# A change to a kernel

A Trainium2 kernel in raw Bass. Each change is traced through the code before it is run; then its result is given, and at the end why.

## The inputs

From the reference program:

~~~python
kernel_name = 'mk_adaln_d1_jaxref_r8_2581e8'
~~~

The reference program's inputs, by name, type and shape:

~~~text
L0_attn_x: float32 [16, 512, 128]
L0_attn_Wq: float32 [128, 128]
L0_attn_bq: float32 [128]
L0_attn_Wk: float32 [128, 128]
L0_attn_bk: float32 [128]
L0_attn_Wv: float32 [128, 128]
L0_attn_bv: float32 [128]
L0_attn_Wo: float32 [128, 128]
L0_attn_bo: float32 [128]
L0_attn_ln_g: float32 [128]
L0_attn_ln_b: float32 [128]
L0_ffn_router_w: float32 [128, 8]
L0_ffn_w_in: float32 [8, 128, 128]
L0_ffn_b_in: float32 [8, 128]
L0_ffn_w_out: float32 [8, 128, 128]
L0_ffn_b_out: float32 [8, 128]
L0_c: float32 [16, 128]
L0_wmod: float32 [128, 768]
~~~

## The kernel

This version passes the check below. Parts that the changes do not touch are left out, as marked.

~~~python
from contextlib import ExitStack
import concourse.bass as bass
from concourse import mybir
F32 = mybir.dt.float32
F32R = mybir.dt.float32r
ALU = mybir.AluOpType
ACT = mybir.ActivationFunctionType
AX = mybir.AxisListType
P = 128
LN_EPS = 1e-5
# ... lines 11 to 22 stand in the diff
    with ExitStack() as ctx:
        def sb(name, shape, dt=F32):
            return ctx.enter_context(nc.sbuf_tensor(name, shape, dt))
        def sem(name):
            return ctx.enter_context(nc.semaphore(name))
# ... lines 28 to 38 left out
        NROW = NE + 3
        rows = sb("rows", [NROW, P])
        cols = sb("cols", [P, NROW])
# ... lines 42 to 50 left out
        win_hi = sb("win_hi", [P, NE, P], F32R)
        win_lo = sb("win_lo", [P, NE, P], F32R)
        wout = sb("wout", [P, NE, P])
# ... lines 54 to 61 stand in the diff
        wmod_sb = sb("wmod_sb", [P, NMOD, P])
        modT = sb("modT", [P, NB, 5])
        gsign_b = sb("gsign_b", [P, NB])
        gabs_b = sb("gabs_b", [P, NB])
        gsign_a = sb("gsign_a", [NB, P])
        gabs_a = sb("gabs_a", [NB, P])
        ga_rows = sb("ga_rows", [NB, 2, P])
        lnb_bc = sb("lnb_bc", [P, NB])
        attn_const = sb("attn_const", [NB, P])
        gates = sb("gates", [P, NB, 2, P])
        x_all = sb("x_all", [P, NB, T, P])
# ... lines 73 to 94 left out
        qT = sb("qT", [P, NTOK])
        v_sb = sb("v_sb", [P, T, P])
# ... lines 97 to 100 left out
        s3 = sb("s3", [P, P])
        outT = sb("outT", [P, NTOK])
        sq = sb("sq", [P, NTOK])
        wog = sb("wog", [P, P])
        ve_o = sb("ve_o", [P, T])
        rstd_o = sb("rstd_o", [P, T])
        st2 = sb("st2", [P, T, 6])
        mv2 = sb("mv2", [P, T, 2])
# ... lines 109 to 115 stand in the diff
        lg = sb("lg", [P, T, NE])
        top = sb("top", [P, T, 8])
        top2 = sb("top2", [P, T, 8])
        lg_cut = sb("lg_cut", [P, T, NE])
        lshift = sb("lshift", [P, T, NE])
        elg = sb("elg", [P, T, NE])
        esum = sb("esum", [P, T])
# ... lines 123 to 170 stand in the diff
        block = ctx.enter_context(nc.Block())
# ... lines 172 to 197 stand in the diff
            pool.memset(top2[:, :, :], 3.0e38).then_inc(s["const_set"], 1)
            pool.wait_ge(s["const_set"], 1)
            pool.affine_select(out=ident[:, :], in_=ident[:, :], compare_op=ALU.not_equal, fill=1.0, base=0,
                               pattern=[[-1, P]], channel_multiplier=1).then_inc(s["const_ready"], 1)
            pool.wait_ge(s["const_set"], 2)
# ... lines 203 to 223 stand in the diff
                pool.tensor_tensor(wog[:, :], wo_gain[:, :], gates[:, n, 0, :], ALU.mult).then_inc(s["wog_ready"], 1)
            def q_norm(n):
                pool.wait_ge(s["qinv_ready"], n + 1)
                pool.tensor_tensor(qn[:, :, :], eq[:, :, :], qinv[:, :].unsqueeze(2).to_broadcast([P, T * HEADS, HEAD_DIM]),
                                   ALU.mult).then_inc(s["qn_ready"], 1)
            def rstd_O(n):
                pool.wait_ge(s["veo_done"], n + 1)
                pool.tensor_tensor(rstd_o[:, :], ve_o[:, :], neg_half[:, :], ALU.pow).then_inc(s["rstdo_ready"], 1)
            def rstd_B(n):
# ... lines 233 to 257 stand in the diff
            la, lb = s["loads_a"], s["loads_b"]
            act.dma_start(c_sb[:, :], c).then_inc(la, DMA)
            act.dma_start(wmod_sb[:, :, :], wmod.rearrange("k (j c) -> k j c", j=NMOD)).then_inc(la, DMA)
            for j, wt in enumerate((Wq, Wv, Wk, Wo)):
                act.dma_start(w_nat[:, j, :], wt).then_inc(la, DMA)
            act.dma_start(rows[0:NE, :], b_in).then_inc(la, DMA)
            for j, r in enumerate((bk, ln_g, ln_b)):
                act.dma_start(rows[NE + j:NE + j + 1, :], r.rearrange("(a n) -> a n", a=1)).then_inc(la, DMA)
            act.dma_start(bo_bc[:, :], bo.rearrange("(a n) -> a n", a=1).to_broadcast([NB, P])).then_inc(la, DMA)
            act.dma_start(bv_mask[:, :], bv.rearrange("(a n) -> a n", a=1).to_broadcast([P, P])).then_inc(la, DMA)
# ... lines 268 to 282 left out
            def h_evac(n):
                act.wait_ge(s["hT_done"], n + 1)
                act.wait_ge(s["modA_ready"], n + 1)
                act.activation(h[:, :], pA[:, :], ACT.Identity, bias=modA[:, 1:2], scale=modA[:, 0:1]).then_inc(s["h_ready"], 1)
                act.activation(h_hi[:, :], pA[:, :], ACT.Identity, bias=modA[:, 1:2], scale=modA[:, 0:1]).then_inc(s["hhi_ready"], 1)
            def h2_evac(n, par):
                act.wait_ge(s["h2T_done"], n + 1)
                act.wait_ge(s["modB_ready"], n + 1)
                act.activation(h2[:, :], pB[:, :], ACT.Identity, bias=modB[:, par, 1:2], scale=modB[:, par, 0:1]).then_inc(s["h2_ready"], 1)
                act.activation(h2_hi[:, par, :], pB[:, :], ACT.Identity, bias=modB[:, par, 1:2], scale=modB[:, par, 0:1]).then_inc(s["h2hi_ready"], 1)
            def exp_k(n):
                act.wait_ge(s["kshift_ready"], n + 1)
                act.activation(ekT[:, :], pA[:, :], ACT.Exp, bias=kshift[:, 0:1], accum_out=ksum[:, :]).then_inc(s["ek_exp"], 1)
            def exp_q(n):
                act.wait_ge(s["qs_ready"], n + 1)
                act.activation(eq[:, :, :], qs[:, :, :], ACT.Exp).then_inc(s["eq_ready"], 1)
# ... lines 299 to 301 left out
            def ek_evac(n):
                act.wait_ge(s["ekT_done"], n + 1)
                act.activation(ek[:, :, :].rearrange("p t c -> p (t c)"), pA[:, :], ACT.Copy).then_inc(s["ek_ready"], 1)
# ... lines 305 to 359 stand in the diff
            mm = pe.matmul
            pe.wait_ge(s["const_ready"], 1)
            pe.wait_ge(s["loads_a"], DMA * LOADS_A)
            for j in range(4):
                pe.transpose(pQT[:, j * P:(j + 1) * P], w_nat[:, j, :], ident[:, :]).then_inc(s["tr_w"], 1)
            pe.transpose(pA[:, 0:NROW], rows[:, :], ident[0:NROW, 0:NROW]).then_inc(s["tr_small"], 1)
            pe.wait_ge(s["silu_ready"], 1)
            pe.transpose(pH[:, 0, 0:NB], silu_c[:, :], ident[0:NB, 0:NB]).then_inc(s["tr_small"], 1)
            pe.wait_ge(s["cols_ready"], 3)
            for i, j in enumerate((1, 0, 4, 3, 5)):
                mm(pB[:, i * NB:(i + 1) * NB], wmod_sb[:, j, :], silu_cT[:, :], start=True, stop=True)
# ... lines 371 to 380 stand in the diff
            def kT(n):
                pe.wait_ge(s["hlo_ready"], n + 1)
                mm(pA[:, :], wk_hi[:, :], h_hi[:, :], start=True, stop=False)
# ... lines 384 to 390 stand in the diff
                    o = pQV[:, t, :, :].rearrange("p a c -> p (a c)")
                    ts = slice(t * P, (t + 1) * P)
                    mm(o, h_hi[:, ts], hi, start=True, stop=False)
                    mm(o, h_hi[:, ts], lo, start=False, stop=False)
                    mm(pQV[:, t, 0, :], bq_ones[:, :], bq_pad[:, :], start=False, stop=False)
                    i = mm(o, h_lo[:, ts], hi, start=False, stop=True)
                i.then_inc(s["qv_done"], 1)
            def ek_back(n):
                pe.wait_ge(s["ek_exp"], n + 1)
                for t in range(T):
                    i = pe.transpose(pA[:, t * P:(t + 1) * P], ekT[:, t * P:(t + 1) * P], ident[:, :])
                i.then_inc(s["ekT_done"], 1)
            def q_turn(n):
                pe.wait_ge(s["v_ready"], n + 1)
                pe.wait_ge(s["qn_ready"], n + 1)
                qf = qn[:, :, :].rearrange("p a d -> p (a d)")
                for t in range(T):
                    i = pe.transpose(pQT[:, t * P:(t + 1) * P], qf[:, t * P:(t + 1) * P], ident[:, :])
                i.then_inc(s["qT_done"], 1)
# ... lines 410 to 424 stand in the diff
            def project(n):
# ... lines 426 to 436 stand in the diff
                i.then_inc(s["h2T_done"], 1)
            def logits(n):
                pe.wait_ge(s["h2hi_ready"], n + 1)
                for t in range(T):
                    i = mm(pB[:, t * NE:(t + 1) * NE], h2[:, t * P:(t + 1) * P], rw[:, :], start=True, stop=True)
# ... lines 442 to 447 stand in the diff
            def hidden(b, par, e):
                if e == 0:
                    pe.wait_ge(s["h2lo_ready"], b + 1)
                w(pe, "gelu_done", NE * b + e - 1)
                o = pH[:, e % 2, :]
# ... lines 453 to 534 stand in the diff
            dve.memset(bq_pad[:, :].bitcast(F32), 0.0)
            dve.memset(bq_ones32[:, :], 0.0)
            dve.memset(bout_hi[:, :].bitcast(F32), 0.0)
            dve.memset(bout_lo[:, :].bitcast(F32), 0.0).then_inc(s["prep_v"], 1)
            dve.wait_ge(s["prep_v"], 1)
            dve.memset(bq_ones32[0:1, :], 1.0)
            dve.memset(bq_ones32[32:33, :], 1.0).then_inc(s["prep_v"], 1)
            dve.wait_ge(s["prep_v"], 2)
            dve.tensor_copy(bq_ones[:, :], bq_ones32[:, :]).then_inc(s["prep_w"], 1)
# ... lines 544 to 552 left out
            dve.tensor_tensor(wk_lo[:, :], pQT[:, 2 * P:3 * P], wk_hi[:, :].bitcast(F32), ALU.subtract).then_inc(s["prep_w"], 1)
            dve.tensor_scalar(wo_gain[:, :], woT[:, :], cols[:, NE + 1:NE + 2], None, ALU.mult).then_inc(s["prep_c"], 1)
# ... lines 555 to 557 left out
                dve.tensor_scalar(modT[:, :, i], pmod[:, i, :], plus, None, ALU.add).then_inc(s["prep_mod"], 1)
            def hold_gate(sign, mag, src, dst, done):
                dve.tensor_scalar(sign, src, 0.0, 2.0, ALU.is_ge, ALU.mult)
                dve.tensor_copy(mag, src).then_inc(s["prep_v"], 1)
                hold_gate.count += 1
                dve.wait_ge(s["prep_v"], hold_gate.count)
                dve.scalar_tensor_tensor(out=mag, in0=mag, scalar=-1.0, in1=src, op0=ALU.mult, op1=ALU.max).then_inc(s["prep_v"], 1)
                hold_gate.count += 1
                dve.wait_ge(s["prep_v"], hold_gate.count)
                dve.tensor_scalar(mag, mag, GATE_MIN, None, ALU.max).then_inc(s["prep_v"], 1)
                hold_gate.count += 1
                dve.wait_ge(s["prep_v"], hold_gate.count)
                dve.scalar_tensor_tensor(out=dst, in0=sign, scalar=-1.0, in1=mag, op0=ALU.add, op1=ALU.mult).then_inc(s[done], 1)
            hold_gate.count = 2
            hold_gate(gsign_b[:, :], gabs_b[:, :], pmod[:, 4, :], modT[:, :, 4], "prep_mod")
            hold_gate(gsign_a[:, :], gabs_a[:, :], pY[0:NB, 0:P], ga_rows[:, 0, :], "rows_ready")
# ... lines 574 to 583 stand in the diff
            dve.tensor_copy(bout_hi[0:2 * NE, :], bout_ld[:, :]).then_inc(s["prep_v"], 1)
            dve.wait_ge(s["prep_v"], hold_gate.count + 1)
            dve.tensor_tensor(bq_pad[32:33, :], bq_ld[32:33, :], bq_tmp[32:33, :].bitcast(F32), ALU.subtract).then_inc(s["prep_w"], 1)
            dve.tensor_tensor(bout_lo[0:2 * NE, :], bout_ld[:, :], bout_hi[0:2 * NE, :].bitcast(F32), ALU.subtract).then_inc(s["prep_w"], 1)
            dve.wait_ge(s["w_hi_ready"], 4)
            dve.tensor_tensor(win_lo[:, :, :], win[:, :, :], win_hi[:, :, :].bitcast(F32), ALU.subtract).then_inc(s["prep_w"], 1)
            dve.wait_ge(s["prep_b"], 1)
            def x_here(n):
                dve.wait_ge(s["x_loaded"], DMA * (n + 1))
            def ln1_stats(n):
                for t in range(T):
                    dve.bn_stats(st1[:, t, :], x_all[:, n, t, :]).then_inc(s["st1_done"], 1)
            def ln1_stats_here(n):
                dve.wait_ge(s["st1_done"], T * n + T)
            def ln1_var(n):
                for t in range(T):
                    dve.bn_aggr(mv1[:, t, :], st1[:, t, :]).then_inc(s["mv1_done"], 1)
                dve.wait_ge(s["mv1_done"], T * n + T)
                dve.tensor_scalar(ve1[:, :], mv1[:, :, 1], LN_EPS, None, ALU.add).then_inc(s["ve1_done"], 1)
            def ln1_apply(n):
                dve.wait_ge(s["rstd1_ready"], n + 1)
                w(dve, "hT_done", n)
                for t in range(T):
                    dve.tensor_scalar(xn1[:, t, :], x_all[:, n, t, :], mv1[:, t, 0:1], rstd1[:, t:t + 1],
                                      ALU.subtract, ALU.mult).then_inc(s["xn1_ready"], 1)
            def h_low(n):
                dve.wait_ge(s["hhi_ready"], n + 1)
                dve.tensor_tensor(h_lo[:, :], h[:, :], h_hi[:, :].bitcast(F32), ALU.subtract).then_inc(s["hlo_ready"], 1)
            def k_max(n):
                dve.wait_ge(s["kT_done"], n + 1)
                dve.tensor_reduce(kmax[:, :], pA[:, :], AX.X, ALU.max).then_inc(s["kmax_done"], 1)
                dve.wait_ge(s["kmax_done"], n + 1)
                dve.tensor_tensor(kbmax[:, :], kmax[:, :], cols[:, NE:NE + 1], ALU.add).then_inc(s["kbmax_done"], 1)
                dve.wait_ge(s["kbmax_done"], n + 1)
                dve.tensor_tensor(kshift[:, :], cols[:, NE:NE + 1], kbmax[:, :], ALU.subtract).then_inc(s["kshift_ready"], 1)
# ... lines 619 to 625 stand in the diff
                                  ALU.subtract).then_inc(s["qs_ready"], 1)
            def q_sum(n):
                dve.wait_ge(s["eq_ready"], n + 1)
                dve.tensor_reduce(qsum[:, :], eq[:, :, :], AX.X, ALU.add).then_inc(s["qsum_done"], 1)
                dve.wait_ge(s["qsum_done"], n + 1)
                dve.reciprocal(qinv[:, :], qsum[:, :]).then_inc(s["qinv_ready"], 1)
            def k_inv(n):
                dve.wait_ge(s["ek_exp"], n + 1)
                dve.reciprocal(kinv[:, :], ksum[:, :]).then_inc(s["kinv_ready"], 1)
            def state_out(n):
# ... lines 636 to 643 left out
                dve.tensor_scalar(smean[:, :], srow[:, :], -1.0 / C, None, ALU.mult).then_inc(s["smean_done"], 1)
                dve.wait_ge(s["smean_done"], n + 1)
                dve.tensor_scalar(s3[:, :], s2[:, :], smean[:, 0:1], None, ALU.add).then_inc(s["s_ready"], 1)
            def out_var(n):
                dve.wait_ge(s["ssq_done"], n + 1)
                dve.tensor_scalar(ve_o[:, :], pSSQ, 1.0 / C, LN_EPS, ALU.mult, ALU.add).then_inc(s["veo_done"], 1)
            def residual1(n):
                dve.wait_ge(s["wo_done"], n + 1)
# ... lines 652 to 658 stand in the diff
            def ln2_stats(n):
                for t in range(T):
                    dve.bn_stats(st2[:, t, :], x_all[:, n, t, :]).then_inc(s["st2_done"], 1)
            def ln2_stats_here(n):
                dve.wait_ge(s["st2_done"], T * n + T)
# ... lines 664 to 668 left out
            def ln2_apply(n):
                dve.wait_ge(s["rstd2_ready"], n + 1)
                w(dve, "h2T_done", n)
                for t in range(T):
                    dve.tensor_scalar(xn2[:, t, :], x_all[:, n, t, :], mv2[:, t, 0:1], rstd2[:, t:t + 1],
                                      ALU.subtract, ALU.mult).then_inc(s["xn2_ready"], 1)
# ... lines 675 to 679 left out
                dve.tensor_copy(lg[:, :, :].rearrange("p t e -> p (t e)"), pB[:, 0:T * NE]).then_inc(s["lg_ready"], 1)
# ... lines 681 to 690 left out
            def gates_out(n):
                dve.wait_ge(s["cut_done"], T * n + T)
                dve.tensor_tensor(chosen[:, :, :], lg[:, :, :], lg_cut[:, :, :], ALU.not_equal).then_inc(s["chosen_done"], 1)
                dve.wait_ge(s["elg_ready"], n + 1)
                dve.tensor_reduce(esum[:, :], elg[:, :, :], AX.X, ALU.add).then_inc(s["esum_done"], 1)
                dve.wait_ge(s["chosen_done"], n + 1)
                dve.tensor_tensor(echosen[:, :, :], elg[:, :, :], chosen[:, :, :], ALU.mult).then_inc(s["echosen_done"], 1)
# ... lines 698 to 779 stand in the diff
        "L0_ffn_b_out", "L0_c", "L0_wmod"]
def kernel(**inputs):
# ... lines 782 to 785 left out
    arrays, args = {}, []
    for name in _INS:
        a = np.ascontiguousarray(inputs[name])
        arrays[f"in_{name}"] = a
        args.append(nc.dram_tensor(f"in_{name}", a.shape, mybir.dt.from_np(a.dtype), kind="ExternalInput").ap())
# ... lines 791 to 796 stand in the diff
~~~

## The check

Each version is built for the chip and then run in the instruction-level simulator with its race detector on. The run must end, and the outputs must be finite and agree with the reference within bounds. A version can fail by a data race, a semaphore race, a deadlock, NaN or inf, wrong values, a read of memory that it has not written, or a refusal by the build. The simulator fills memory that was never written with NaN and refuses most reads of bytes that still belong to an earlier tile. The race detector takes semaphore waits and drains, with what follows from them, as order. Queue order serves between TensorE's matmuls and transposes, except in the row-tile case below; on another engine it does not order a compute instruction's write after an earlier compute instruction's read, whatever the distance. It also counts as data races, when nothing orders them, two engines on one PSUM bank and 32-partition quadrant, reads included; two matmuls from different row tiles of one tiling mode into one bank and quadrant; and two Pool instructions in which different Q7 cores both read or both write the same 16 partitions, the cores being counted from each operand's start partition. A wait on an engine's compute instruction covers its earlier compute instructions. Most reads of SBUF or PSUM bytes last written under another tensor's name are refused, padding included.

## Change 1, to the kernel above

~~~diff
--- before.py
+++ after.py
@@ -11,12 +11,15 @@
 GATE_MIN = 0.25
 HEAD_DIM = 8
 DMA = 16
-def adaln_block(nc, x, Wq, bq, Wk, bk, Wv, bv, Wo, bo, ln_g, ln_b, router_w, w_in, b_in, w_out, b_out, c, wmod, out, gate_scratch):
+def adaln_block(nc, x, Wq, bq, Wk, bk, Wv, bv, Wo, bo, ln_g, ln_b, router_w, w_in, b_in, w_out, b_out, c, wmod, out, gate_scratch, route_scratch):
     NB, NTOK, C = x.shape
     T = NTOK // P
     NE = router_w.shape[1]
     HEADS = C // HEAD_DIM
     NMOD = wmod.shape[1] // C
+    ROW = 32
+    U = 4
+    PARTS = 4
     assert C == P and NTOK == 512 and NE == 8 and w_in.shape[2] == P and NMOD == 6
     x_v = x.rearrange("b (p t) c -> b p (t c)", t=T)
     out_v = out.rearrange("b (p t) c -> b p (t c)", t=T)
@@ -54,8 +57,6 @@
         bout_ld = sb("bout_ld", [2 * NE, P])
         bout_hi = sb("bout_hi", [P, P], F32R)
         bout_lo = sb("bout_lo", [P, P], F32R)
-        sel32 = sb("sel32", [P, NE, P])
-        sel = sb("sel", [P, NE, P], F32R)
         c_sb = sb("c_sb", [NB, P])
         silu_c = sb("silu_c", [NB, P])
         silu_cT = sb("silu_cT", [P, NB])
@@ -109,7 +110,8 @@
         ve2 = sb("ve2", [P, T])
         rstd2 = sb("rstd2", [P, T])
         xn2 = sb("xn2", [P, T, P])
-        modB = sb("modB", [P, 2, 3])
+        modB = sb("modB", [P, 2, 2])
+        modG = sb("modG", [P, 2, 1])
         h2 = sb("h2", [P, NTOK])
         h2_hi = sb("h2_hi", [P, 2, NTOK], F32R)
         h2_lo = sb("h2_lo", [P, 2, NTOK], F32R)
@@ -123,48 +125,49 @@
         einv = sb("einv", [P, T])
         chosen = sb("chosen", [P, T, NE])
         echosen = sb("echosen", [P, T, NE])
-        gate = sb("gate", [P, T, NE])
         gate_hi = sb("gate_hi", [P, T, NE], F32R)
         gate2 = sb("gate2", [P, T, P])
         gateT = sb("gateT", [P, 2, NTOK], F32R)
-        u = sb("u", [P, 2, NTOK])
-        v = sb("v", [P, 2, NTOK])
+        gate_rows = sb("gate_rows", [ROW + NE, NTOK])
+        gate_bc = sb("gate_bc", [P, 2, NE, NTOK])
+        u = sb("u", [P, U, NTOK])
+        v = sb("v", [P, U, NTOK])
         yg = sb("yg", [P, NTOK])
         pH = ctx.enter_context(nc.psum_tensor("pH", [P, 2, NTOK], F32))
-        pG = ctx.enter_context(nc.psum_tensor("pG", [P, NTOK], F32))
+        pC = ctx.enter_context(nc.psum_tensor("pC", [P, NTOK], F32))
         pY = ctx.enter_context(nc.psum_tensor("pY", [P, NTOK], F32))
         pB = ctx.enter_context(nc.psum_tensor("pB", [P, NTOK], F32))
         pQV = ctx.enter_context(nc.psum_tensor("pQV", [P, T, 2, P], F32))
         pA = ctx.enter_context(nc.psum_tensor("pA", [P, NTOK], F32))
         pQV_flat = pQV[:, :, :, :].rearrange("p t w c -> p (t w c)")
         pQT = pQV_flat[:, 0:NTOK]
-        pS = pQV_flat[:, NTOK:NTOK + P]
-        pSSQ = pQV_flat[:, NTOK + P:NTOK + P + T]
+        pS = pC[:, 0:P]
+        pSSQ = pB[:, T * NE:T * NE + T]
         q_view = pQV[:, :, 0, :].rearrange("p t (h d) -> p t h d", d=HEAD_DIM)
         s = {n: sem(n) for n in (
             "x_loaded loads_a loads_b const_set const_ready silu_ready tr_w tr_small cols_ready w_hi_ready prep_w mm_mod prep_mod "
-            "mm_const rows_ready gates_stored gates_loaded prep_v prep_b prep_c sel_ready "
+            "mm_const rows_ready gates_stored gates_loaded prep_v prep_b prep_c  "
             "st1_done mv1_done ve1_done rstd1_ready xn1_ready "
             "hT_done modA_ready h_ready hhi_ready hlo_ready kT_done kmax_done kbmax_done kshift_ready ek_exp kinv_ready qv_done qmax_done qs_ready v_ready "
             "eq_ready qsum_done qinv_ready qn_ready ekT_done ek_ready qT_done qT_ready state_done s1_done s2_done smean_done s_ready out_done "
             "outT_ready sq_ready ssq_done veo_done rstdo_ready xg_ready wog_ready wo_done x1_ready st2_done mv2_done ve2_done rstd2_ready xn2_ready "
             "modB_ready h2T_done h2_ready h2hi_ready h2lo_ready logits_done lg_ready top_done top2_done cut_done lshift_ready elg_ready "
             "esum_done einv_done chosen_done echosen_done gate_done ghi_done gate2_ready gateT_done gateT_ready "
-            "mm1_done gelu_done pg_done v_done mm2_done yg_ready yT_done out_ready stored"
-        ).split()}
+            "gf_ready row_stored modG_ready mm1_done gelu_done v_done mm2_done yg_ready yT_done out_ready stored"
+        ).split() + [f"part{j}_{half}" for j in range(PARTS) for half in range(2)]}
         def w(eng, name, value):
             if not (isinstance(value, int) and value <= 0):
                 eng.wait_ge(s[name], value)
         LOADS_A = 12
         LOADS_B = 7
-        N_FULL = NB - 3
+        N_FULL = NB - 4
         def run(eng, step):
-            for b in (-3, -2, -1, 0):
+            for b in (-4, -3, -2, -1, 0):
                 step(b, b % 2)
-            with eng.Fori(1, N_FULL - 1, 2) as i:
+            with eng.Fori(1, N_FULL - 2, 2) as i:
                 step(i, 1)
                 step(i + 1, 0)
-            for b in range(N_FULL, NB + 1):
+            for b in range(N_FULL - 1, NB + 1):
                 step(b, b % 2)
         def has(b, stage):
             return not isinstance(b, int) or 0 <= b + stage < NB
@@ -172,26 +175,37 @@
         @block.sync
         def _(sp):
             sp.dma_start(x_all[:, 0, :, :], x_v[0]).then_inc(s["x_loaded"], DMA)
-            for n in (1, 2):
-                sp.wait_ge(s["x_loaded"], DMA * n)
-                sp.dma_start(x_all[:, n, :, :], x_v[n]).then_inc(s["x_loaded"], DMA)
-            sp.wait_ge(s["rows_ready"], 3)
-            sp.dma_start(gate_scratch, ga_rows[:, :, :].rearrange("b w c -> b (w c)")).then_inc(s["gates_stored"], DMA)
-            sp.wait_ge(s["gates_stored"], DMA)
-            sp.dma_start(gates[:, :, :, :].rearrange("p b w c -> p (b w c)"),
-                         gate_scratch.rearrange("(a b) n -> a (b n)", a=1).to_broadcast([P, NB * 2 * P])).then_inc(s["gates_loaded"], DMA)
-            with sp.Fori(3, NB) as i:
-                sp.wait_ge(s["x_loaded"], DMA * i)
-                sp.dma_start(x_all[:, i, :, :], x_v[i]).then_inc(s["x_loaded"], DMA)
-            with sp.Fori(0, NB) as i:
-                sp.wait_ge(s["out_ready"], i + 1)
-                sp.dma_start(out_v[i], x_all[:, i, :, :]).then_inc(s["stored"], DMA)
+            def spread_mod_gates():
+                sp.wait_ge(s["rows_ready"], 3)
+                sp.dma_start(gate_scratch, ga_rows[:, :, :].rearrange("b w c -> b (w c)")).then_inc(s["gates_stored"], DMA)
+                sp.wait_ge(s["gates_stored"], DMA)
+                sp.dma_start(gates[:, :, :, :].rearrange("p b w c -> p (b w c)"),
+                             gate_scratch.rearrange("(a b) n -> a (b n)", a=1).to_broadcast([P, NB * 2 * P])).then_inc(s["gates_loaded"], DMA)
+            def step(b, par):
+                nxt = (par + 1) % 2
+                if has(b, 5):
+                    sp.wait_ge(s["x_loaded"], DMA * (b + 5))
+                    sp.dma_start(x_all[:, b + 5, :, :], x_v[b + 5]).then_inc(s["x_loaded"], DMA)
+                if isinstance(b, int) and b == -3:
+                    spread_mod_gates()
+                if has(b, -1):
+                    sp.wait_ge(s["out_ready"], b)
+                    sp.dma_start(out_v[b - 1], x_all[:, b - 1, :, :]).then_inc(s["stored"], DMA)
+                if has(b, 1):
+                    sp.wait_ge(s["gf_ready"], b + 2)
+                    sp.dma_start(route_scratch[nxt], gate_rows[ROW:ROW + NE, :]).then_inc(s["row_stored"], DMA)
+                    sp.wait_ge(s["row_stored"], DMA * (b + 2))
+                    for j in range(PARTS):
+                        es = slice(j * NE // PARTS, (j + 1) * NE // PARTS)
+                        sp.dma_start(gate_bc[:, nxt, es, :].rearrange("p e n -> p (e n)"),
+                                     route_scratch[nxt, es, :].rearrange("(a e) n -> a (e n)", a=1).to_broadcast([P, NE // PARTS * NTOK])
+                                     ).then_inc(s[f"part{j}_{nxt}"], DMA)
+            run(sp, step)
             sp.wait_ge(s["stored"], DMA * NB)
         @block.gpsimd
         def _(pool):
             pool.memset(ident[:, :], 0.0).then_inc(s["const_set"], 1)
             pool.memset(blockmask[:, :], 1.0).then_inc(s["const_set"], 1)
-            pool.memset(sel32[:, :, :], 0.0).then_inc(s["const_set"], 1)
             pool.memset(neg_half[:, :], -0.5)
             pool.memset(ones_col[:, :], 1.0)
             pool.memset(gate2[:, :, :], 0.0)
@@ -203,21 +217,20 @@
             bm = blockmask[:, :].rearrange("p (h d) -> p h d", d=HEAD_DIM)
             pool.affine_select(out=bm, in_=bm, compare_op=ALU.is_ge, fill=0.0, base=0,
                                pattern=[[-HEAD_DIM, HEADS], [0, HEAD_DIM]], channel_multiplier=1).then_inc(s["const_set"], 1)
-            pool.wait_ge(s["const_set"], 5)
+            pool.wait_ge(s["const_set"], 4)
             pool.affine_select(out=bm, in_=bm, compare_op=ALU.is_ge, fill=0.0, base=HEAD_DIM - 1,
                                pattern=[[HEAD_DIM, HEADS], [0, HEAD_DIM]], channel_multiplier=-1).then_inc(s["const_ready"], 1)
-            pool.affine_select(out=sel32[:, :, :], in_=sel32[:, :, :], compare_op=ALU.not_equal, fill=1.0, base=0,
-                               pattern=[[-1, NE], [0, P]], channel_multiplier=1).then_inc(s["const_set"], 1)
-            pool.wait_ge(s["const_set"], 6)
-            pool.affine_select(out=sel32[:, :, :], in_=sel32[:, :, :], compare_op=ALU.not_equal, fill=1.0, base=-NE,
-                               pattern=[[-1, NE], [0, P]], channel_multiplier=1).then_inc(s["const_ready"], 1)
             def rstd_L(n):
                 pool.wait_ge(s["ve1_done"], n + 1)
                 pool.tensor_tensor(rstd1[:, :], ve1[:, :], neg_half[:, :], ALU.pow).then_inc(s["rstd1_ready"], 1)
             def mod_A(n):
                 pool.tensor_copy(modA[:, :], modT[:, n, 0:2]).then_inc(s["modA_ready"], 1)
             def mod_B(n, par):
-                pool.tensor_copy(modB[:, par, :], modT[:, n, 2:5]).then_inc(s["modB_ready"], 1)
+                w(pool, "h2hi_ready", n - 1)
+                pool.tensor_copy(modB[:, par, :], modT[:, n, 2:4]).then_inc(s["modB_ready"], 1)
+            def mod_G(b, par):
+                w(pool, "yg_ready", b - 1)
+                pool.tensor_copy(modG[:, par, :], modT[:, b, 4:5]).then_inc(s["modG_ready"], 1)
             def gated_const(n):
                 pool.tensor_tensor(x_all[:, n, :, :], x_all[:, n, :, :],
                                    gates[:, n, 1, :].unsqueeze(1).to_broadcast([P, T, P]), ALU.add).then_inc(s["xg_ready"], 1)
@@ -233,25 +246,29 @@
                 pool.wait_ge(s["ve2_done"], n + 1)
                 pool.tensor_tensor(rstd2[:, :], ve2[:, :], neg_half[:, :], ALU.pow).then_inc(s["rstd2_ready"], 1)
             def step(b, par):
+                if isinstance(b, int) and b == -3:
+                    pool.wait_ge(s["prep_mod"], 5)
                 if isinstance(b, int) and b == -2:
-                    pool.wait_ge(s["prep_mod"], 5)
                     pool.wait_ge(s["gates_loaded"], DMA)
                     pool.wait_ge(s["prep_c"], 1)
-                if has(b, 1) and has(b, 1):
-                    w(pool, "out_ready", b)
+                if has(b, 1):
                     mod_B(b + 1, (par + 1) % 2)
+                if has(b, 0):
+                    mod_G(b, par)
+                if has(b, 3):
+                    w(pool, "hhi_ready", b + 3)
+                    mod_A(b + 3)
                 if has(b, 2):
-                    w(pool, "hhi_ready", b + 2)
-                    mod_A(b + 2)
                     pool.wait_ge(s["xn1_ready"], T * (b + 3))
                     w(pool, "wo_done", b + 2)
                     gated_const(b + 2)
-                    q_norm(b + 2)
+                    rstd_O(b + 2)
                 if has(b, 3):
-                    rstd_L(b + 3)
+                    q_norm(b + 3)
                 if has(b, 2):
-                    rstd_O(b + 2)
                     rstd_B(b + 2)
+                if has(b, 4):
+                    rstd_L(b + 4)
             run(pool, step)
         @block.scalar
         def _(act):
@@ -305,55 +322,62 @@
             def qT_evac(n):
                 act.wait_ge(s["qT_done"], n + 1)
                 act.activation(qT[:, :], pQT, ACT.Copy).then_inc(s["qT_ready"], 1)
+            def v_evac(n):
+                act.wait_ge(s["qs_ready"], n + 1)
+                act.activation(v_sb[:, :, :], pQV[:, :, 1, :], ACT.Copy).then_inc(s["v_ready"], 1)
             def outT_evac(n):
                 act.wait_ge(s["out_done"], n + 1)
-                act.activation(sq[:, :], pA[:, :], ACT.Square).then_inc(s["sq_ready"], 1)
-                act.activation(outT[:, :], pA[:, :], ACT.Copy).then_inc(s["outT_ready"], 1)
+                act.activation(sq[:, :], pC[:, :], ACT.Square).then_inc(s["sq_ready"], 1)
+                act.activation(outT[:, :], pC[:, :], ACT.Copy).then_inc(s["outT_ready"], 1)
             def gateT_evac(n, par):
                 act.wait_ge(s["gateT_done"], n + 1)
+                w(act, "row_stored", DMA * n)
+                act.activation(gate_rows[ROW:ROW + NE, :], pB[ROW:ROW + NE, :], ACT.Copy).then_inc(s["gf_ready"], 1)
                 act.activation(gateT[:, par, :], pB[:, :], ACT.Copy).then_inc(s["gateT_ready"], 1)
             def gelu(b, e):
                 act.wait_ge(s["mm1_done"], NE * b + e + 1)
-                w(act, "v_done", NE * b + e - 1)
-                act.activation(u[:, e % 2, :], pH[:, e % 2, :], ACT.Gelu_apprx_tanh, bias=cols[:, e:e + 1]).then_inc(s["gelu_done"], 1)
+                w(act, "v_done", NE * b + e - U + 1)
+                act.activation(u[:, e % U, :], pH[:, e % 2, :], ACT.Gelu_apprx_tanh, bias=cols[:, e:e + 1]).then_inc(s["gelu_done"], 1)
             def y_gate(b, par):
                 act.wait_ge(s["mm2_done"], NE * (b + 1))
-                act.activation(yg[:, :], pY[:, :], ACT.Copy, scale=modB[:, par, 2:3]).then_inc(s["yg_ready"], 1)
+                act.wait_ge(s["modG_ready"], b + 1)
+                act.activation(yg[:, :], pY[:, :], ACT.Copy, scale=modG[:, par, 0:1]).then_inc(s["yg_ready"], 1)
             def step(b, par):
-                M, B, A = has(b, 0), has(b, 1), has(b, 2)
+                M, B, A2, A1 = has(b, 0), has(b, 1), has(b, 2), has(b, 3)
+                nxt = (par + 1) % 2
+                if M:
+                    gelu(b, 0)
+                if A1:
+                    h_evac(b + 3)
+                if B:
+                    h2_evac(b + 1, nxt)
+                if M:
+                    gelu(b, 1)
                 if has(b, -1):
-                    y_gate(b - 1, (par + 1) % 2)
-                if M:
-                    gelu(b, 0)
-                if A:
-                    h_evac(b + 2)
-                if M:
-                    gelu(b, 1)
-                if B:
-                    h2_evac(b + 1, (par + 1) % 2)
+                    y_gate(b - 1, nxt)
                 if M:
                     gelu(b, 2)
                     gelu(b, 3)
-                if A:
-                    exp_k(b + 2)
-                    exp_q(b + 2)
+                if A2:
+                    outT_evac(b + 2)
                 if B:
                     exp_router(b + 1)
-                if A:
-                    ek_evac(b + 2)
+                if A1:
+                    exp_k(b + 3)
+                    exp_q(b + 3)
+                    v_evac(b + 3)
                 if M:
                     gelu(b, 4)
-                if A:
-                    qT_evac(b + 2)
-                if M:
                     gelu(b, 5)
-                if B:
-                    gateT_evac(b + 1, (par + 1) % 2)
-                if A:
-                    outT_evac(b + 2)
+                if A1:
+                    ek_evac(b + 3)
                 if M:
                     gelu(b, 6)
                     gelu(b, 7)
+                if A1:
+                    qT_evac(b + 3)
+                if B:
+                    gateT_evac(b + 1, nxt)
             run(act, step)
         @block.tensor
         def _(pe):
@@ -371,10 +395,10 @@
             mm(pY[0:NB, 0:P], silu_cT[:, :], wmod_sb[:, 2, :], start=True, stop=True)
             pe.wait_ge(s["w_hi_ready"], 3)
             mm(pY[0:NB, P:2 * P], lnb_bc[:, :], woT[:, :], start=True, stop=True).then_inc(s["mm_mod"], 1)
-            pe.wait_ge(s["prep_w"], 8)
+            pe.wait_ge(s["prep_w"], 7)
             def hT(n):
                 pe.wait_ge(s["xn1_ready"], T * (n + 1))
-                w(pe, "outT_ready", n)
+                w(pe, "ek_ready", n)
                 for t in range(T):
                     i = pe.transpose(pA[:, t * P:(t + 1) * P], xn1[:, t, :], ident[:, :])
                 i.then_inc(s["hT_done"], 1)
@@ -384,7 +408,7 @@
                 mm(pA[:, :], wk_lo[:, :], h_hi[:, :], start=False, stop=False)
                 mm(pA[:, :], wk_hi[:, :], h_lo[:, :], start=False, stop=True).then_inc(s["kT_done"], 1)
             def qv(n):
-                w(pe, "x1_ready", T * n)
+                w(pe, "qT_ready", n)
                 hi = wqv_hi[:, :, :].rearrange("p a c -> p (a c)")
                 lo = wqv_lo[:, :, :].rearrange("p a c -> p (a c)")
                 for t in range(T):
@@ -410,15 +434,18 @@
             def state(n):
                 pe.wait_ge(s["v_ready"], n + 1)
                 pe.wait_ge(s["ek_ready"], n + 1)
+                w(pe, "x1_ready", T * n)
                 for t in range(T):
                     i = mm(pS, ek[:, t, :], v_sb[:, t, :], start=(t == 0), stop=(t == T - 1))
                 i.then_inc(s["state_done"], 1)
             def attend(n):
                 pe.wait_ge(s["s_ready"], n + 1)
                 pe.wait_ge(s["qT_ready"], n + 1)
-                mm(pA[:, :], s3[:, :], qT[:, :], start=True, stop=True).then_inc(s["out_done"], 1)
+                mm(pC[:, :], s3[:, :], qT[:, :], start=True, stop=True).then_inc(s["out_done"], 1)
             def ssq(n):
                 pe.wait_ge(s["sq_ready"], n + 1)
+                w(pe, "lg_ready", n)
+                w(pe, "top_done", T * n)
                 for t in range(T):
                     i = mm(pSSQ[:, t:t + 1], sq[:, t * P:(t + 1) * P], ones_col[:, :], start=True, stop=True)
                 i.then_inc(s["ssq_done"], 1)
@@ -426,11 +453,10 @@
                 pe.wait_ge(s["outT_ready"], n + 1)
                 pe.wait_ge(s["wog_ready"], n + 1)
                 for t in range(T):
-                    i = mm(pQT[:, t * P:(t + 1) * P], outT[:, t * P:(t + 1) * P], wog[:, :], start=True, stop=True)
+                    i = mm(pC[:, t * P:(t + 1) * P], outT[:, t * P:(t + 1) * P], wog[:, :], start=True, stop=True)
                 i.then_inc(s["wo_done"], 1)
             def h2T(n):
                 pe.wait_ge(s["xn2_ready"], T * (n + 1))
-                w(pe, "out_ready", n - 1)
                 w(pe, "gateT_ready", n)
                 for t in range(T):
                     i = pe.transpose(pB[:, t * P:(t + 1) * P], xn2[:, t, :], ident[:, :])
@@ -442,6 +468,8 @@
                 i.then_inc(s["logits_done"], 1)
             def gate_turn(n):
                 pe.wait_ge(s["gate2_ready"], n + 1)
+                w(pe, "out_ready", n - 1)
+                w(pe, "veo_done", n + 2 if not isinstance(n, int) else min(n + 2, NB))
                 for t in range(T):
                     i = pe.transpose(pB[:, t * P:(t + 1) * P], gate2[:, t, :], ident[:, :])
                 i.then_inc(s["gateT_done"], 1)
@@ -453,82 +481,78 @@
                 mm(o, win_hi[:, e, :], h2_hi[:, par, :], start=True, stop=False)
                 mm(o, win_lo[:, e, :], h2_hi[:, par, :], start=False, stop=False)
                 mm(o, win_hi[:, e, :], h2_lo[:, par, :], start=False, stop=True).then_inc(s["mm1_done"], 1)
-            def spread_gate(b, par, e):
+            def combine(b, par, e):
                 if e == 0:
                     pe.wait_ge(s["gateT_ready"], b + 1)
-                w(pe, "v_done", NE * b + e)
-                mm(pG[:, :], sel[:, e, :], gateT[:, par, :], start=True, stop=True).then_inc(s["pg_done"], 1)
-            def combine(b, par, e):
-                if e == 0:
                     w(pe, "yg_ready", b)
                     mm(pY[:, :], bout_hi[:, :], gateT[:, par, :], start=True, stop=False)
                     mm(pY[:, :], bout_lo[:, :], gateT[:, par, :], start=False, stop=False)
                 pe.wait_ge(s["v_done"], NE * b + e + 1)
-                mm(pY[:, :], wout[:, e, :], v[:, e % 2, :], start=False, stop=(e == NE - 1)).then_inc(s["mm2_done"], 1)
+                mm(pY[:, :], wout[:, e, :], v[:, e % U, :], start=False, stop=(e == NE - 1)).then_inc(s["mm2_done"], 1)
             def y_turn(b):
+                clip = (lambda n: n) if not isinstance(b, int) else (lambda n: min(n, NB))
                 pe.wait_ge(s["yg_ready"], b + 1)
-                w(pe, "gateT_ready", b + 2 if not isinstance(b, int) else min(b + 2, NB))
+                w(pe, "lg_ready", clip(b + 3))
+                w(pe, "top_done", T * clip(b + 3))
+                w(pe, "veo_done", clip(b + 4))
                 for t in range(T):
                     i = pe.transpose(pB[:, t * P:(t + 1) * P], yg[:, t * P:(t + 1) * P], ident[:, :])
                 i.then_inc(s["yT_done"], 1)
             def step(b, par):
-                M, B, A = has(b, 0), has(b, 1), has(b, 2)
+                Y, M, B, A2, A1 = has(b, -1), has(b, 0), has(b, 1), has(b, 2), has(b, 3)
                 nxt = (par + 1) % 2
                 if M:
                     hidden(b, par, 0)
-                    spread_gate(b, par, 0)
-                if A:
-                    hT(b + 2)
-                if has(b, -1):
-                    y_turn(b - 1)
-                if M:
-                    hidden(b, par, 1)
-                    combine(b, par, 0)
-                    spread_gate(b, par, 1)
-                if A:
-                    kT(b + 2)
+                if A1:
+                    hT(b + 3)
                 if B:
                     h2T(b + 1)
+                if Y:
+                    combine(b - 1, nxt, 6)
+                if M:
+                    hidden(b, par, 1)
+                if A2:
+                    state(b + 2)
+                if Y:
+                    combine(b - 1, nxt, 7)
                 if M:
                     hidden(b, par, 2)
-                    combine(b, par, 1)
-                    spread_gate(b, par, 2)
-                if A:
-                    qv(b + 2)
                 if B:
                     logits(b + 1)
-                if M:
+                if A1:
+                    kT(b + 3)
+                if M:
+                    combine(b, par, 0)
                     hidden(b, par, 3)
+                if A1:
+                    qv(b + 3)
+                if A2:
+                    attend(b + 2)
+                if M:
+                    combine(b, par, 1)
+                    hidden(b, par, 4)
+                if A2:
+                    ssq(b + 2)
+                    project(b + 2)
+                if M:
                     combine(b, par, 2)
-                    spread_gate(b, par, 3)
-                    hidden(b, par, 4)
+                    hidden(b, par, 5)
+                if Y:
+                    y_turn(b - 1)
+                if M:
                     combine(b, par, 3)
-                    spread_gate(b, par, 4)
-                if A:
-                    ek_back(b + 2)
-                    state(b + 2)
-                if M:
-                    hidden(b, par, 5)
+                    hidden(b, par, 6)
+                if A1:
+                    ek_back(b + 3)
+                if M:
                     combine(b, par, 4)
-                    spread_gate(b, par, 5)
-                if A:
-                    q_turn(b + 2)
+                    hidden(b, par, 7)
+                if A1:
+                    q_turn(b + 3)
                 if B:
                     gate_turn(b + 1)
-                if A:
-                    attend(b + 2)
-                if M:
-                    hidden(b, par, 6)
+                if M:
                     combine(b, par, 5)
-                    spread_gate(b, par, 6)
-                if A:
-                    ssq(b + 2)
-                    project(b + 2)
-                if M:
-                    hidden(b, par, 7)
-                    combine(b, par, 6)
-                    spread_gate(b, par, 7)
-                    combine(b, par, 7)
             run(pe, step)
         @block.vector
         def _(dve):
@@ -574,10 +598,9 @@
             dve.tensor_tensor(attn_const[:, :], pY[0:NB, P:2 * P], bo_bc[:, :], ALU.add).then_inc(s["rows_ready"], 1)
             dve.wait_ge(s["rows_ready"], 2)
             dve.tensor_tensor(ga_rows[:, 1, :], ga_rows[:, 0, :], attn_const[:, :], ALU.mult).then_inc(s["rows_ready"], 1)
-            dve.wait_ge(s["const_ready"], 3)
+            dve.wait_ge(s["const_ready"], 2)
             dve.wait_ge(s["loads_a"], DMA * LOADS_A)
             dve.tensor_tensor(bv_mask[:, :], bv_mask[:, :], blockmask[:, :], ALU.mult).then_inc(s["prep_b"], 1)
-            dve.tensor_copy(sel[:, :, :], sel32[:, :, :]).then_inc(s["prep_w"], 1)
             dve.wait_ge(s["loads_b"], DMA * LOADS_B)
             dve.tensor_copy(bq_pad[0:1, :], bq_ld[0:1, :]).then_inc(s["prep_w"], 1)
             dve.tensor_copy(bq_tmp[32:33, :], bq_ld[32:33, :])
@@ -619,7 +642,6 @@
             def q_shift(n):
                 dve.wait_ge(s["qv_done"], n + 1)
                 dve.tensor_reduce(qmax[:, :].rearrange("p (t h) -> p t h", t=T), q_view, AX.X, ALU.max).then_inc(s["qmax_done"], 1)
-                dve.tensor_copy(v_sb[:, :, :], pQV[:, :, 1, :]).then_inc(s["v_ready"], 1)
                 dve.wait_ge(s["qmax_done"], n + 1)
                 dve.tensor_tensor(qs[:, :, :].rearrange("p (t h) d -> p t h d", t=T), q_view,
                                   qmax[:, :].rearrange("p (t h) -> p t h", t=T).unsqueeze(3).to_broadcast([P, T, HEADS, HEAD_DIM]),
@@ -652,7 +674,7 @@
                 dve.wait_ge(s["rstdo_ready"], n + 1)
                 dve.wait_ge(s["xg_ready"], n + 1)
                 for t in range(T):
-                    dve.scalar_tensor_tensor(out=x_all[:, n, t, :], in0=pQT[:, t * P:(t + 1) * P], scalar=rstd_o[:, t:t + 1],
+                    dve.scalar_tensor_tensor(out=x_all[:, n, t, :], in0=pC[:, t * P:(t + 1) * P], scalar=rstd_o[:, t:t + 1],
                                              in1=x_all[:, n, t, :], op0=ALU.mult, op1=ALU.add).then_inc(s["x1_ready"], 1)
             def x1_here(n):
                 dve.wait_ge(s["x1_ready"], T * n + T)
@@ -698,82 +720,86 @@
                 dve.wait_ge(s["esum_done"], n + 1)
                 dve.reciprocal(einv[:, :], esum[:, :]).then_inc(s["einv_done"], 1)
                 dve.wait_ge(s["einv_done"], n + 1)
-                dve.tensor_tensor(gate[:, :, :], echosen[:, :, :], einv[:, :].unsqueeze(2).to_broadcast([P, T, NE]),
+                w(dve, "gateT_done", n)
+                gate = gate2[:, :, ROW:ROW + NE]
+                dve.tensor_tensor(gate, echosen[:, :, :], einv[:, :].unsqueeze(2).to_broadcast([P, T, NE]),
                                   ALU.mult).then_inc(s["gate_done"], 1)
                 dve.wait_ge(s["gate_done"], n + 1)
-                dve.tensor_copy(gate_hi[:, :, :], gate[:, :, :]).then_inc(s["ghi_done"], 1)
+                dve.tensor_copy(gate_hi[:, :, :], gate).then_inc(s["ghi_done"], 1)
                 dve.wait_ge(s["ghi_done"], n + 1)
-                w(dve, "gateT_done", n)
                 dve.tensor_copy(gate2[:, :, 0:NE], gate_hi[:, :, :].bitcast(F32))
-                dve.tensor_tensor(gate2[:, :, NE:2 * NE], gate[:, :, :], gate_hi[:, :, :].bitcast(F32),
+                dve.tensor_tensor(gate2[:, :, NE:2 * NE], gate, gate_hi[:, :, :].bitcast(F32),
                                   ALU.subtract).then_inc(s["gate2_ready"], 1)
-            def weigh(b, e):
+            def weigh(b, par, e):
                 dve.wait_ge(s["gelu_done"], NE * b + e + 1)
-                dve.wait_ge(s["pg_done"], NE * b + e + 1)
-                w(dve, "mm2_done", NE * b + e - 1)
-                dve.tensor_tensor(v[:, e % 2, :], u[:, e % 2, :], pG[:, :], ALU.mult).then_inc(s["v_done"], 1)
+                dve.wait_ge(s[f"part{e * PARTS // NE}_{par}"], DMA // 2 * (b + 2 - par))
+                w(dve, "mm2_done", NE * b + e - U + 1)
+                dve.tensor_tensor(v[:, e % U, :], u[:, e % U, :], gate_bc[:, par, e, :], ALU.mult).then_inc(s["v_done"], 1)
             def residual2(b):
                 dve.wait_ge(s["yT_done"], b + 1)
                 xb = x_all[:, b, :, :]
                 dve.tensor_tensor(xb, pB[:, :].rearrange("p (t c) -> p t c", t=T), xb, ALU.add).then_inc(s["out_ready"], 1)
             def step(b, par):
-                M, B, A, L = has(b, 0), has(b, 1), has(b, 2), has(b, 3)
+                Y, M, B, A2, A1, L = has(b, -1), has(b, 0), has(b, 1), has(b, 2), has(b, 3), has(b, 4)
                 nxt = (par + 1) % 2
-                if M:
-                    weigh(b, 0)
-                if B:
-                    ln2_apply(b + 1)
-                if has(b, -1):
-                    residual2(b - 1)
-                if A:
-                    h_low(b + 2)
-                if M:
-                    weigh(b, 1)
+                if Y:
+                    weigh(b - 1, nxt, 7)
+                if A1:
+                    h_low(b + 3)
+                if M:
+                    weigh(b, par, 0)
+                if A2:
+                    state_out(b + 2)
                 if B:
                     h2_low(b + 1, nxt)
-                if A:
-                    k_max(b + 2)
-                if L:
-                    x_here(b + 3)
-                if M:
-                    weigh(b, 2)
-                if A:
-                    q_shift(b + 2)
+                if M:
+                    weigh(b, par, 1)
+                if A1:
+                    k_max(b + 3)
                 if B:
                     route(b + 1)
-                if L:
-                    ln1_stats(b + 3)
-                    ln1_stats_here(b + 3)
-                if M:
-                    weigh(b, 3)
-                if L:
-                    ln1_var(b + 3)
-                if A:
-                    k_inv(b + 2)
-                    q_sum(b + 2)
-                if M:
-                    weigh(b, 4)
+                if M:
+                    weigh(b, par, 2)
+                if A1:
+                    q_shift(b + 3)
+                if A2:
+                    out_var(b + 2)
+                if M:
+                    weigh(b, par, 3)
+                if A2:
+                    residual1(b + 2)
+                    x1_here(b + 2)
+                if A1:
+                    k_inv(b + 3)
+                if A2:
+                    ln2_stats(b + 2)
                 if B:
                     gates_out(b + 1)
-                if A:
-                    state_out(b + 2)
+                if A1:
+                    q_sum(b + 3)
+                if M:
+                    weigh(b, par, 4)
+                if A2:
+                    ln2_stats_here(b + 2)
                 if L:
-                    ln1_apply(b + 3)
-                if M:
-                    weigh(b, 5)
-                if A:
-                    out_var(b + 2)
-                    residual1(b + 2)
-                    x1_here(b + 2)
-                if M:
-                    weigh(b, 6)
-                if A:
-                    ln2_stats(b + 2)
-                    ln2_stats_here(b + 2)
-                if M:
-                    weigh(b, 7)
-                if A:
+                    x_here(b + 4)
+                if Y:
+                    residual2(b - 1)
+                if A2:
                     ln2_var(b + 2)
+                if L:
+                    ln1_stats(b + 4)
+                    ln1_stats_here(b + 4)
+                if M:
+                    weigh(b, par, 5)
+                if L:
+                    ln1_var(b + 4)
+                if A2:
+                    ln2_apply(b + 2)
+                if M:
+                    weigh(b, par, 6)
+                if L:
+                    ln1_apply(b + 4)
             run(dve, step)
 _INS = ["L0_attn_x", "L0_attn_Wq", "L0_attn_bq", "L0_attn_Wk", "L0_attn_bk", "L0_attn_Wv", "L0_attn_bv", "L0_attn_Wo",
         "L0_attn_bo", "L0_attn_ln_g", "L0_attn_ln_b", "L0_ffn_router_w", "L0_ffn_w_in", "L0_ffn_b_in", "L0_ffn_w_out",
@@ -791,6 +817,7 @@
     x_shape = arrays["in_L0_attn_x"].shape
     out = nc.dram_tensor("out", x_shape, F32, kind="ExternalOutput").ap()
     gate_scratch = nc.dram_tensor("gate_scratch", (x_shape[0], 2 * P), F32, kind="Internal").ap()
-    adaln_block(nc, *args, out, gate_scratch)
+    route_scratch = nc.dram_tensor("route_scratch", (2, arrays["in_L0_ffn_router_w"].shape[1], 4 * P), F32, kind="Internal").ap()
+    adaln_block(nc, *args, out, gate_scratch, route_scratch)
     r = run_bass_kernel_spmd(nc, [arrays], core_ids=[0])
     return r.results[0]["out"]
~~~

### Trace

Step 1. The diff, hunk by hunk.
- Signature gains `route_scratch`; `ROW=32`, `U=4`, `PARTS=4`.
- `sel32`, `sel` and `gate` go. `modB` shrinks to two columns; `modG`, `gate_rows`, `gate_bc` arrive; `u`, `v` get 4 slots.
- PSUM: `pG` becomes `pC`; `pS` moves to `pC`, `pSSQ` to `pB[:, 32:36]`.
- Semaphores `gf_ready`, `row_stored`, `modG_ready` and eight `part*` replace `sel_ready`, `pg_done`. `run` starts at -4.
- SP becomes a step pipeline that spreads router gates through DRAM.
- Pool: `const_set` counts, `mod_B`/`mod_G`, order. ACT: `v_evac`, `gate_rows`, order. PE: waits, `combine`, order. DVE: `weigh`, `gate2`, order.
- Host: a DRAM tensor.

Step 2. Space and names. PSUM holds pH 2 + pC 1 + pY 1 + pB 1 + pQV 2 + pA 1 = 8 banks, which fits exactly. Semaphores come to about 108, below the 256 on the core, of which some are reserved. SBUF grows by 32 KiB (`gate_bc`) + 8 (`u`, `v`) + 2 (`gate_rows`) - 8 (`sel`), about 34 KiB; some tensors are not printed, so no total can be formed. `pS` and `pSSQ` keep their names, so left-out users follow them.

Step 3. Loop coverage. With NB=8, `N_FULL`=4: static -4..0, `Fori(1, 2, 2)` runs 1 and 2, then 3..8. With NB=16: 1..10 in the loop, then 11..16. The largest loop b is NB-6, so `b + 5` = NB-1 stays in range. Parity agrees in both halves.

Step 4. Prologue counts. `const_set` now gets ident 1, blockmask 2, `top2` 3, first `bm` select 4; `wait_ge(const_set, 4)` matches. `const_ready` reaches 2, and DVE waits for 2. The `sel` copy carried one `prep_w` increment; PE's wait drops from 8 to 7. Both agree. The `gate2` memset lies before the Pool wait behind `const_ready` 2, so DVE's writes follow it.

Step 5. Are router gates right in value? `gate2` columns 0:8 hold hi, 8:16 lo, 32:40 the full gate. The transpose puts the gate at `pB[32:40]`, tokens in t*128+p order, as in `h2T`. ACT copies partitions 32:40 to the same partitions, which is legal. `gateT` rows 32:40 now hold nonzero values, but `bout_hi` and `bout_lo` were zeroed over 128 rows and filled only in 0:16, so they add nothing to pY.

Step 6. The DRAM round trip. SP at b=-1 waits `gf_ready` 1, stores to `route_scratch[0]`, waits `row_stored` 16, then issues four loads. `weigh(0,0,e)` waits 8*(0+2-0)=16; b=1, par 1 waits 16; b=2 waits 32: right. Can a reload overwrite `gate_bc` in use? At b=1, SP first waits `out_ready` 1; DVE runs `weigh(0,..,7)` before `residual2(0)`, so half 0 is free. The same wait proves earlier reads of `route_scratch[nxt]` landed, since `weigh` waited for each part. No part semaphore has two DMAs in flight. `gate_rows` reuse is closed by `w(act, "row_stored", DMA * n)`.

Step 7. Slots of `u` and `v`. `gelu` waits `v_done` 8b+e-3, which covers index 8b+e-4, the previous user. `weigh` waits `mm2_done` 8b+e-3 likewise. `weigh(b-1, nxt, 7)` needs comb 3 of b-1, issued in the prior PE step.

Step 8. pB, the most shared bank. Per step: `h2T(b+1)`, `logits(b+1)`, `ssq(b+2)`, `y_turn(b-1)`, `gate_turn(b+1)`. `h2T` waits `gateT_ready` b+1, after both ACT reads. `logits` waits `h2hi_ready`, after both h2 evacuations. `ssq` waits `lg_ready` b+2 and `top_done` T*(b+2). `y_turn` waits `veo_done` b+3. `gate_turn` waits `out_ready` b and `veo_done` b+3, clipped to NB.
Does anything else in `route` read pB after `top_done`? Lines 681 to 690 are left out; nothing printed shows it.
The tail: at b=NB-1, `y_turn(NB-2)` lost its `gateT_ready` wait, yet `combine(NB-1, 0)` earlier on PE waits `gateT_ready` NB. At b=NB, `y_turn(NB-1)` follows `yg_ready` NB, which rests on `weigh(NB-1,7)`, issued after `residual2(NB-2)` on DVE. At the head, `h2T(0)` waits xn2, which DVE makes after `out_var(0)`.

Step 9. pC, pQV, pA, pY. `state` waits `x1_ready` T*n; `attend` waits `s_ready`; `project` waits `outT_ready`, incremented after the `sq` read; `residual1` waits `wo_done`. `qv` waits `qT_ready` n. `v_evac` waits `qs_ready`, so ACT and DVE do not share pQV, and `q_turn` waits `v_ready`. `hT` waits `ek_ready` n. pY's group runs combine 0..5 in step b and 6, 7 in step b+1, before `combine(b+1, 0)`, which waits `yg_ready`.

Step 10. Overwrites across the longer pipeline. `v_sb` (n) is written after `qv(n)`, which PE issues after `state(n-1)`. `ek` follows `ek_back(n)`, likewise. `qT` follows `q_turn(n)`, after `attend(n-1)`. `eq` and `qinv` follow `qv(n)`, which waits `qT_ready` n and thus Pool's `qn_ready`. `modB[par]` reuse waits `h2hi_ready` n-1; `modG[par]` waits `yg_ready` b-1. `gate2` and `gate_hi` wait `gateT_done` n before the first write. DVE's `mv1` rewrite follows `h_low` of the previous block, whose wait covers `xn1_ready`; `mv2` follows `h2_low`. `kinv` rewrite follows `state_out`, which waits its own `smean_done`.

Step 11. Deadlock, middle step b. PE opens on values of step b-1. ACT `y_gate(b-1)` needs combine 7, which needs `weigh(b-1,7)`, first on DVE. `out_var` needs `ssq`, which needs `route(b+1)`, earlier on DVE. `residual1` needs Pool's `rstd_O`, placed before `q_norm`, while DVE runs `q_sum` later: consistent. `weigh(b,5)` needs gelu 5, behind `v_evac`, already fed by `q_shift`. `gate_turn(0)` at b=-1 wants `veo_done` 2; `out_var(1)` runs in that DVE step. `x_here(b+4)` needs the load SP issued in step b-1. SP's `gf_ready` b+2 comes at the end of ACT step b and depends on no later SP work. No cycle appears.

Step 12. Weighing. No printed line leaves an access unordered or a count wrong. The riskiest new access is the refill of `gate_bc[:, nxt]`, closed by `sp.wait_ge(s["out_ready"], b)`. What remains open is the unseen part of `route` against `ssq`, and the unformed SBUF total. The forecast is a pass.

Verdict before the run: it passes the check (chance of passing: 86 in 100).

### Result

The version passed the check.

## Why change 1 passed

A near version failed with a semaphore race:

~~~text
SemaphoreRace: SP (I-80) increments semaphore 194:part3 from 16 to 32 and is not ordered after DVE (I-2603)'s wait for it >= 16, which can be met by SP (I-71) (incremented it to 16) and also by this update: on hardware the wait may pass after either.
~~~

From that version to this one:

~~~diff
--- before.py
+++ after.py
@@ -154,6 +154,6 @@
             "modB_ready h2T_done h2_ready h2hi_ready h2lo_ready logits_done lg_ready top_done top2_done cut_done lshift_ready elg_ready "
             "esum_done einv_done chosen_done echosen_done gate_done ghi_done gate2_ready gateT_done gateT_ready "
-            "gf_ready row_stored part0 part1 part2 part3 modG_ready mm1_done gelu_done v_done mm2_done yg_ready yT_done out_ready stored"
-        ).split()}
+            "gf_ready row_stored modG_ready mm1_done gelu_done v_done mm2_done yg_ready yT_done out_ready stored"
+        ).split() + [f"part{j}_{half}" for j in range(PARTS) for half in range(2)]}
         def w(eng, name, value):
             if not (isinstance(value, int) and value <= 0):
@@ -200,5 +200,5 @@
                         sp.dma_start(gate_bc[:, nxt, es, :].rearrange("p e n -> p (e n)"),
                                      route_scratch[nxt, es, :].rearrange("(a e) n -> a (e n)", a=1).to_broadcast([P, NE // PARTS * NTOK])
-                                     ).then_inc(s[f"part{j}"], DMA)
+                                     ).then_inc(s[f"part{j}_{nxt}"], DMA)
             run(sp, step)
             sp.wait_ge(s["stored"], DMA * NB)
@@ -733,5 +733,5 @@
             def weigh(b, par, e):
                 dve.wait_ge(s["gelu_done"], NE * b + e + 1)
-                dve.wait_ge(s[f"part{e * PARTS // NE}"], DMA * (b + 1))
+                dve.wait_ge(s[f"part{e * PARTS // NE}_{par}"], DMA // 2 * (b + 2 - par))
                 w(dve, "mm2_done", NE * b + e - U + 1)
                 dve.tensor_tensor(v[:, e % U, :], u[:, e % U, :], gate_bc[:, par, e, :], ALU.mult).then_inc(s["v_done"], 1)
~~~

The place where the near version broke is the completion count of the `gate_bc` loads.

In step b, SP loads block b+1 while DVE may still have to wait for block b's parts. At b=0 SP waits only for `x_loaded` 80, `gf_ready` 2 and `row_stored` 32, and none of them follows `weigh(0, par, 6)`.

The near version had one `part{j}` for both halves and waited for `DMA * (b + 1)`. Its message says that I-80 raises `part3` from 16 to 32, unordered after DVE's wait for 16. I-71 and I-80 are likely the loads for blocks 0 and 1. The rule: a later increment must be ordered after the pending wait, or after the increments that the wait counts.

Here `part{j}_{nxt}` and `DMA // 2 * (b + 2 - par)` give each half its own count: 16 for b=0, 16 for b=1, 32 for b=2. The next increment of a half belongs to block b+2. SP issues it in step b+1, after `sp.wait_ge(s["out_ready"], b)`, there with value b+1. `residual2(b)` follows `weigh(b, 7)` on DVE, so all waits on that half have passed.

The Trainium skill's DMA page describes the chip hazard: with two DMAs sharing a semaphore, a later one's early completions can fill the count. A run of the near version on a chip: not run.

The trace in hindsight. The forecast was right. Step 6 decided it: waits of 16, 16 and 32, the `out_ready` 1 wait before the reload of half 0, and "No part semaphore has two DMAs in flight". Recounts agree: 108 semaphores, about 34 KiB of SBUF growth, loop steps 1 and 2 at NB=8. Step 8 left `route`'s unseen lines open and step 2 the SBUF total; the pass settles both for this check. Step 10's closures for `mv2` and `kinv` rested partly on left-out lines.

To carry over. When loads for alternating buffer halves are issued ahead, check that each completion semaphore's next increment is ordered after the consumer's pending wait on it, or after the increments that the wait counts; if it is not, add that order, or give each half its own semaphore and count, as here, and check those in the same way.
